# A change to a kernel

A Trainium2 kernel in raw Bass. Each change is traced through the code before it is run; then its result is given, and at the end why.

## The inputs

From the reference program:

~~~python
kernel_name = 'mk_conv_preact_d1_conv_nchw512_1f59f2'
_drawn_inputs = setup_inputs
def setup_inputs(seed: int = 0):
    np.random.seed(seed)
    _w = jnp.asarray
    def _rec_inputs():
        import jax
        import jax.numpy as jnp
        _gk = jax.random.key(seed)
        x = -8.268e-05 + 0.9999 * jax.random.normal(jax.random.fold_in(_gk, 1), (32, 512, 56, 56), jnp.float32)
        return x
    x = _rec_inputs()
    def _L0_conv_setup():
        import jax, jax.numpy as jnp
        import numpy as np
        key = jax.random.key(seed)
        ks = jax.random.split(key, 7)
        N, C_in, H, W = (32, 512, 56, 56)
        C_sq, C_e1, C_e3 = (64, 256, 256)
        return {'x': jax.random.normal(ks[0], (N, C_in, H, W), dtype=jnp.float32), 'squeeze_w': jax.random.normal(ks[1], (C_sq, C_in), dtype=jnp.float32) * 0.05, 'squeeze_b': jax.random.normal(ks[2], (C_sq,), dtype=jnp.float32) * 0.05, 'expand1x1_w': jax.random.normal(ks[3], (C_e1, C_sq), dtype=jnp.float32) * 0.05, 'expand1x1_b': jax.random.normal(ks[4], (C_e1,), dtype=jnp.float32) * 0.05, 'expand3x3_w': jax.random.normal(ks[5], (C_e3, C_sq, 3, 3), dtype=jnp.float32) * 0.05, 'expand3x3_b': jax.random.normal(ks[6], (C_e3,), dtype=jnp.float32) * 0.05}
    _L0_conv_all = _L0_conv_setup()
    _L0_conv_in = {k: v for k, v in _L0_conv_all.items() if k in ('squeeze_w', 'squeeze_b', 'expand1x1_w', 'expand1x1_b', 'expand3x3_w', 'expand3x3_b', )}
    del _L0_conv_all
    return {
        "x": x,
        "L0_conv_squeeze_w": _L0_conv_in["squeeze_w"],
        "L0_conv_squeeze_b": _L0_conv_in["squeeze_b"],
        "L0_conv_expand1x1_w": _L0_conv_in["expand1x1_w"],
        "L0_conv_expand1x1_b": _L0_conv_in["expand1x1_b"],
        "L0_conv_expand3x3_w": _L0_conv_in["expand3x3_w"],
        "L0_conv_expand3x3_b": _L0_conv_in["expand3x3_b"],
    }
def setup_inputs(seed=0):
    import zlib
    import numpy as np
    out = dict(_drawn_inputs(seed))
    spreads = {}
    factors = {'L0_conv_squeeze_b': 3.107, 'L0_conv_expand1x1_b': 2.802}
    for name, (base, spread) in spreads.items():
        noise = np.random.default_rng([zlib.crc32(name.encode()), seed]).standard_normal(out[name].shape)
        drawn = base * np.exp(spread * noise) if base else spread * noise
        out[name] = jnp.asarray(drawn.astype(out[name].dtype))
    for name, factor in factors.items():
        out[name] = (out[name] * factor).astype(out[name].dtype)
    return out
~~~

## The kernel

This version passes the check below.

~~~python
from contextlib import ExitStack
import concourse.bass as bass
from concourse import mybir
F32 = mybir.dt.float32
F32R = mybir.dt.float32r
U32 = mybir.dt.uint32
ALU = mybir.AluOpType
ACT = mybir.ActivationFunctionType
P = 128
EPS = 1e-5
GROUPS = 32
QUARTERS = 4
STATS_WIDTH = 6
NORM_STEPS = 19
def fire_kernel(nc, x, squeeze_w, squeeze_b, expand1_w, expand3_w, expand_b, group_mean, out):
    N, C, H, W = x.shape
    S = squeeze_b.shape[0]
    KC = C // P
    KS = 3
    E = expand1_w.shape[1]
    MC = E // P
    ROWS = H // QUARTERS
    HALF = ROWS // 2
    QC, HCOLS = ROWS * W, HALF * W
    PW = W + 2
    PAIRS = QUARTERS * 2 * MC
    assert 2 * S == P and C == 2 * E and N % 2 == 0 and N >= 6 and HCOLS <= 512 and HCOLS % 2 == 0
    TILES = [(0, False), (MC, True), (1, False), (MC + 1, True)]
    x_v = x.rearrange("n (k p) h w -> n p k (h w)", p=P)
    out_v = out.rearrange("n (k p) h w -> n p k (h w)", p=P)
    with ExitStack() as ctx:
        def sb(name, shape, dtype=F32):
            return ctx.enter_context(nc.sbuf_tensor(name, shape, dtype))
        def sem(name):
            return ctx.enter_context(nc.semaphore(name))
        images = [sb(f"image{b}", [P, KC, H * W]) for b in range(2)]
        parts = [sb(f"parts{b}", [P, H + 2, PW], F32R) for b in range(2)]
        beside = [sb(f"beside{b}", [P, H + 2, W], F32R) for b in range(2)]
        below = [sb(f"below{b}", [P, H, W], F32R) for b in range(2)]
        squeezed = [sb(f"squeezed{b}", [P, ROWS, W + 1]) for b in range(2)]
        w3_high = sb("w3_high", [P, KS, KS * E], F32R)
        w3_low_beside = sb("w3_low_beside", [P, KS, E], F32R)
        w3_low_below = sb("w3_low_below", [P, E], F32R)
        w3_low_last = sb("w3_low_last", [P, E], F32R)
        w1_high = sb("w1_high", [P, E], F32R)
        w1_low = sb("w1_low", [P, E], F32R)
        wsq_raw = sb("wsq_raw", [P, KC, P])
        wsq = sb("wsq", [P, KC, P])
        shift_terms = sb("shift_terms", [P, P])
        ones = sb("ones", [P, 1])
        averager = sb("averager", [P, P])
        sq_bias_raw = sb("sq_bias_raw", [P, 1])
        sq_bias = sb("sq_bias", [P, 1])
        e_bias = sb("e_bias", [P, KC])
        pieces = sb("pieces", [P, KC, 2 * QUARTERS, STATS_WIDTH])
        mean_var = sb("mean_var", [P, KC, 2])
        off_mean = sb("off_mean", [P, KC])
        off_square = sb("off_square", [P, KC])
        neg_mean = sb("neg_mean", [P, KC])
        inner_var = sb("inner_var", [P, KC])
        variance = sb("variance", [P, KC])
        std = sb("std", [P, KC])
        r0 = sb("r0", [P, KC])
        r0_square = sb("r0_square", [P, KC])
        r0_miss = sb("r0_miss", [P, KC])
        r0_fix = sb("r0_fix", [P, KC])
        rstd = sb("rstd", [P, KC])
        tile_banks = [ctx.enter_context(nc.psum_tensor(f"tile{b}", [P, 2, 512], F32)) for b in range(3)]
        TILE_BANKS = [0, 1, 0, 2]
        sq_banks = [ctx.enter_context(nc.psum_tensor(f"squeeze{b}", [P, 512], F32)) for b in range(2)]
        mean_ps = sq_banks[1][:, HCOLS:HCOLS + 2 * KC].rearrange("p (k t) -> p k t", t=2)
        spread_ps = sq_banks[1][:, HCOLS + 2 * KC:HCOLS + 3 * KC]
        shift_ps = sq_banks[1][:, HCOLS + 3 * KC:HCOLS + 3 * KC + 1]
        weights_landed = sem("weights_landed")
        consts_landed = sem("consts_landed")
        landed = [[sem(f"landed{b}_{q}") for q in range(QUARTERS)] for b in range(2)]
        landed_early = sem("landed_early")
        stored = [[sem(f"stored{b}_{q}") for q in range(QUARTERS)] for b in range(2)]
        ones_set = sem("ones_set")
        stored_last = sem("stored_last")
        borders_zeroed = sem("borders_zeroed")
        weights_high = sem("weights_high")
        weights_low = sem("weights_low")
        weights_ready = sem("weights_ready")
        pieces_done = sem("pieces_done")
        channels_done = sem("channels_done")
        mean_done = sem("mean_done")
        spread_done = sem("spread_done")
        norm_step = sem("norm_step")
        std_done = sem("std_done")
        shift_done = sem("shift_done")
        squeeze_done = sem("squeeze_done")
        squeezed_done = sem("squeezed_done")
        beside_done = sem("beside_done")
        parts_done = sem("parts_done")
        below_done = sem("below_done")
        tile_done = sem("tile_done")
        relu_done = sem("relu_done")
        added = sem("added")
        def wait(eng, semaphore, count):
            if not isinstance(count, int) or count > 0:
                eng.wait_ge(semaphore, count)
        def images_run(eng, period):
            period(0, 0, True, True, first=True)
            period(1, 1, True, True)
            with nc.Fori(1, N // 2 - 1, engines=bass.OrderedEngineSet([eng.engine]), hint_back_edge=True) as n:
                for b in range(2):
                    period(n * 2 + b, b, True, True)
            period(N - 2, 0, True, False)
            period(N - 1, 1, False, False)
        def quarter(b, q):
            return images[b][:, :, q * QC:(q + 1) * QC]
        w3_raw = quarter(1, QUARTERS - 1)[:, 0:KS, 0:KS * E]
        w1_raw = quarter(1, QUARTERS - 1)[:, KS, 0:E]
        block = ctx.enter_context(nc.Block())
        @block.sync
        def _(sp):
            def load(i, b, q):
                sp.dma_start(quarter(b, q), x_v[i, :, :, q * QC:(q + 1) * QC]).then_inc(landed[b][q], 16)
            for q in range(QUARTERS - 1):
                load(0, 0, q)
            for chunks, there in ((slice(0, KC // 2), landed_early), (slice(KC // 2, KC), landed[0][QUARTERS - 1])):
                sp.dma_start(quarter(0, QUARTERS - 1)[:, chunks, :],
                             x_v[0, :, chunks, (QUARTERS - 1) * QC:QUARTERS * QC]).then_inc(there, 16)
            sp.dma_start(wsq_raw[:, :, :], squeeze_w).then_inc(consts_landed, 16)
            sp.dma_start(e_bias[:, :], expand_b).then_inc(consts_landed, 16)
            sp.dma_start(averager[:, :], group_mean).then_inc(consts_landed, 16)
            for h in range(2):
                sp.dma_start(sq_bias_raw[h * S:(h + 1) * S], squeeze_b).then_inc(consts_landed, 16)
            for h in range(2):
                sp.dma_start(w3_raw[h * S:(h + 1) * S], expand3_w).then_inc(weights_landed, 16)
                sp.dma_start(w1_raw[h * S:(h + 1) * S], expand1_w).then_inc(weights_landed, 16)
            for q in range(QUARTERS):
                if q == QUARTERS - 1:
                    sp.wait_ge(weights_ready, 1)
                load(1, 1, q)
            def period(i, b, has_next, has_second, first=False):
                if has_second:
                    for q in range(QUARTERS):
                        wait(sp, stored[b][q], (i - b) * 8 + 16)
                        load(i + 2, b, q)
            images_run(sp, period)
            for b in range(2):
                for q in range(QUARTERS):
                    of_tiles = b == 1 and q == QUARTERS - 1
                    sp.wait_ge(stored[b][q], 16 * (N // 2 - of_tiles))
            sp.wait_ge(stored_last, 16 * len(TILES))
        @block.tensor
        def _(pe):
            def squeeze(i, b, q):
                bank = sq_banks[q % 2]
                wait(pe, squeezed_done, i * QUARTERS + q - 1)
                if q == 1:
                    wait(pe, norm_step, i * NORM_STEPS + NORM_STEPS)
                for k in range(KC):
                    for h in range(2):
                        last = pe.matmul(bank[h * S:(h + 1) * S, 0:HCOLS], wsq[:, k, 0:S],
                                         images[b][:, k, q * QC + h * HCOLS:q * QC + (h + 1) * HCOLS],
                                         start=k == 0, stop=k == KC - 1)
                last.then_inc(squeeze_done, 1)
            def group_means(i):
                wait(pe, channels_done, i * KC + KC)
                wait(pe, squeezed_done, i * QUARTERS)
                pe.matmul(mean_ps, averager[:, :], mean_var[:, :, :], start=True, stop=True).then_inc(mean_done, 1)
            def group_spread(i):
                wait(pe, norm_step, i * NORM_STEPS + 4)
                pe.matmul(spread_ps, averager[:, :], off_square[:, :], start=True, stop=True).then_inc(spread_done, 1)
            def bias_shift(i):
                wait(pe, norm_step, i * NORM_STEPS + 18)
                pe.matmul(shift_ps, shift_terms[:, :], ones[:, :], start=True, stop=True).then_inc(shift_done, 1)
            def passes(b, is3, m):
                cols = slice(m * P, (m + 1) * P)
                if not is3:
                    return [(w1_high[:, cols], parts[b], 1, 1), (w1_low[:, cols], parts[b], 1, 1)]
                high = [(w3_high[:, dy, dx * E + m * P:dx * E + (m + 1) * P], parts[b], dy, dx)
                        for dy in range(KS) for dx in range(KS)]
                low = [(w3_low_beside[:, dy, cols], beside[b], dy, 0) for dy in range(KS)]
                return high + low + [(w3_low_below[:, cols], below[b], 0, 0), (w3_low_last[:, cols], parts[b], 2, 2)]
            def tile(i, b, q, t):
                chunk, is3 = TILES[t]
                banks = tile_banks[TILE_BANKS[t]]
                wait(pe, added, i * PAIRS + 2 * MC * q + t - (3 if is3 else 1))
                todo = passes(b, is3, chunk % MC)
                for n, (w, layout, r, c) in enumerate(todo):
                    for h in range(2):
                        r0 = q * ROWS + h * HALF + r
                        last = pe.matmul(banks[:, h, 0:HCOLS], w, layout[:, r0:r0 + HALF, c:c + W],
                                         start=n == 0, stop=n == len(todo) - 1)
                last.then_inc(tile_done, 1)
            def period(i, b, has_next, has_second, first=False):
                for q in range(QUARTERS):
                    wait(pe, parts_done, i * QUARTERS + min(q + 2, QUARTERS))
                    wait(pe, below_done, i * QUARTERS + min(q + 2, QUARTERS))
                    tile(i, b, q, 0)
                    tile(i, b, q, 1)
                    if has_next and q == 2:
                        group_means(i + 1)
                    if has_next and q == 3:
                        bias_shift(i + 1)
                        squeeze(i + 1, 1 - b, 0)
                        squeeze(i + 1, 1 - b, 1)
                    tile(i, b, q, 2)
                    if has_next and q == 3:
                        squeeze(i + 1, 1 - b, 2)
                        squeeze(i + 1, 1 - b, 3)
                    tile(i, b, q, 3)
                    if has_next and q == 2:
                        group_spread(i + 1)
            pe.wait_ge(consts_landed, 5 * 16)
            group_means(0)
            group_spread(0)
            pe.wait_ge(ones_set, 1)
            bias_shift(0)
            for q in range(QUARTERS):
                squeeze(0, 0, q)
            pe.wait_ge(weights_ready, 1)
            images_run(pe, period)
        @block.scalar
        def _(act):
            def root(i):
                wait(act, norm_step, i * NORM_STEPS + 5)
                act.activation(std[:, :], variance[:, :], ACT.Sqrt).then_inc(std_done, 1)
            def unload_squeeze(i, b, q):
                to = squeezed[q % 2]
                wait(act, norm_step, i * NORM_STEPS + NORM_STEPS)
                wait(act, squeeze_done, i * QUARTERS + q + 1)
                wait(act, parts_done, i * QUARTERS + q - 1)
                wait(act, below_done, i * QUARTERS + q - 1)
                for h in range(2):
                    rows = slice(h * HALF, (h + 1) * HALF)
                    half = slice(h * S, (h + 1) * S)
                    src = sq_banks[q % 2][half, 0:HCOLS].rearrange("p (r c) -> p r c", c=W)
                    act.activation(to[0:S, rows, 1:W + 1], src, ACT.Relu, bias=sq_bias[half, :])
                    last = act.activation(to[S:P, rows, 0:W], src, ACT.Relu, bias=sq_bias[half, :])
                last.then_inc(squeezed_done, 1)
                act.wait_ge(squeezed_done, i * QUARTERS + q + 1)
                act.activation(below[b][S:P, q * ROWS:(q + 1) * ROWS, 0:W - 1],
                               to[S:P, :, 1:W], ACT.Copy).then_inc(below_done, 1)
            def relu(i, q, t):
                chunk = TILES[t][0]
                banks = tile_banks[TILE_BANKS[t]][:, :, 0:HCOLS]
                wait(act, tile_done, i * PAIRS + 2 * MC * q + t + 1)
                act.activation(banks, banks, ACT.Relu, bias=e_bias[:, chunk:chunk + 1]).then_inc(relu_done, 1)
            def store(i, b, q):
                wait(act, added, i * PAIRS + 2 * MC * (q + 1))
                act.dma_start(out_v[i, :, :, q * QC:(q + 1) * QC], quarter(b, q)).then_inc(stored[b][q], 16)
            def store_tile(i, b, q, t):
                chunk, cols = TILES[t][0], slice(q * QC, (q + 1) * QC)
                wait(act, added, i * PAIRS + 2 * MC * q + t + 1)
                act.dma_start(out_v[i, :, chunk, cols], images[b][:, chunk, cols]).then_inc(stored_last, 16)
            def period(i, b, has_next, has_second, first=False):
                for q in range(QUARTERS):
                    relu(i, q, 0)
                    if q > 0:
                        store(i, b, q - 1)
                    elif not first:
                        store(i - 1, 1 - b, QUARTERS - 1)
                    if not has_next and q == QUARTERS - 1:
                        for t in range(1, len(TILES)):
                            relu(i, q, t)
                            store_tile(i, b, q, t - 1)
                        store_tile(i, b, q, len(TILES) - 1)
                        break
                    relu(i, q, 1)
                    if has_next and q == 3:
                        unload_squeeze(i + 1, 1 - b, 0)
                        unload_squeeze(i + 1, 1 - b, 1)
                    relu(i, q, 2)
                    if has_next and q == 2:
                        root(i + 1)
                    if has_next and q == 3:
                        unload_squeeze(i + 1, 1 - b, 2)
                        unload_squeeze(i + 1, 1 - b, 3)
                    relu(i, q, 3)
            root(0)
            act.wait_ge(consts_landed, 5 * 16)
            act.wait_ge(borders_zeroed, 1)
            for q in range(QUARTERS):
                unload_squeeze(0, 0, q)
            images_run(act, period)
        @block.gpsimd
        def _(pool):
            for b in range(2):
                for tensor in (parts[b], beside[b]):
                    for row in (0, H + 1):
                        pool.memset(tensor[:, row, :].bitcast(U32), 0)
                for col in (0, PW - 1):
                    pool.memset(parts[b][:, 1:H + 1, col:col + 1].bitcast(U32), 0)
                pool.memset(below[b][:, :, W - 1:W].bitcast(U32), 0)
                pool.memset(below[b][:, 0, 0:W - 1].bitcast(U32), 0)
                pool.memset(squeezed[b][:, :, 0:1], 0.0)
                last = pool.memset(squeezed[b][:, :, W:W + 1], 0.0)
            last.then_inc(borders_zeroed, 1)
            pool.memset(ones[:, :], 1.0).then_inc(ones_set, 1)
            pool.wait_ge(weights_landed, 4 * 16)
            pool.tensor_copy(w3_high[:, :, :], w3_raw)
            pool.tensor_copy(w1_high[:, :], w1_raw).then_inc(weights_high, 1)
            def low(dst, raw, high):
                return pool.tensor_tensor(dst, raw, high.bitcast(F32), ALU.subtract)
            pool.wait_ge(weights_high, 1)
            for h in range(2):
                half = slice(h * S, (h + 1) * S)
                tap = slice(h * E, (h + 1) * E)
                low(w3_low_beside[half, :, :], w3_raw[half, :, tap], w3_high[half, :, tap])
                low(w3_low_below[half, :], w3_raw[half, h, 2 * E:], w3_high[half, h, 2 * E:]).then_inc(weights_low, 1)
                pool.wait_ge(weights_low, h + 1)
            low(w3_low_last[:, :], w3_raw[:, KS - 1, 2 * E:], w3_high[:, KS - 1, 2 * E:])
            low(w1_low[:, :], w1_raw, w1_high[:, :]).then_inc(weights_ready, 1)
        @block.vector
        def _(dve):
            def statistics(i, b, q, k):
                if k == 0:
                    wait(dve, landed[b][q], (i - b) * 8 + 16)
                    wait(dve, channels_done, i * KC)
                pieces_of(b, q, k)
            def pieces_of(b, q, k):
                for h in range(2):
                    cols = slice(q * QC + h * HCOLS, q * QC + (h + 1) * HCOLS)
                    dve.bn_stats(pieces[:, k, 2 * q + h, :], images[b][:, k, cols]).then_inc(pieces_done, 1)
            def pieces_wait(i):
                wait(dve, pieces_done, i * (2 * QUARTERS * KC) + 2 * QUARTERS * KC)
                wait(dve, mean_done, i)
            def channel_statistics(i):
                for k in range(KC):
                    dve.bn_aggr(mean_var[:, k, :], pieces[:, k, :, :]).then_inc(channels_done, 1)
            def step(i, n, instruction, then_wait=False):
                instruction.then_inc(norm_step, 1)
                if then_wait:
                    wait(dve, norm_step, i * NORM_STEPS + n)
            def norm_means(i):
                wait(dve, mean_done, i + 1)
                wait(dve, channels_done, i * KC + KC)
                step(i, 1, dve.tensor_tensor(off_mean[:, :], mean_var[:, :, 0], mean_ps[:, :, 0], ALU.subtract))
                step(i, 2, dve.tensor_scalar(neg_mean[:, :], mean_ps[:, :, 0], -1.0, None, ALU.mult))
                step(i, 3, dve.tensor_scalar(inner_var[:, :], mean_ps[:, :, 1], EPS, None, ALU.add), True)
                step(i, 4, dve.tensor_tensor(off_square[:, :], off_mean[:, :], off_mean[:, :], ALU.mult))
            def norm_variance(i):
                wait(dve, spread_done, i + 1)
                wait(dve, norm_step, i * NORM_STEPS + 4)
                step(i, 5, dve.tensor_tensor(variance[:, :], inner_var[:, :], spread_ps, ALU.add), True)
            def norm_weights(i):
                wait(dve, std_done, i + 1)
                step(i, 6, dve.reciprocal(r0[:, :], std[:, :]), True)
                step(i, 7, dve.tensor_tensor(r0_square[:, :], r0[:, :], r0[:, :], ALU.mult), True)
                step(i, 8, dve.tensor_tensor(r0_miss[:, :], r0_square[:, :], variance[:, :], ALU.mult), True)
                step(i, 9, dve.tensor_scalar(r0_fix[:, :], r0_miss[:, :], -0.5, 1.5, ALU.mult, ALU.add), True)
                step(i, 10, dve.tensor_tensor(rstd[:, :], r0[:, :], r0_fix[:, :], ALU.mult), True)
                wait(dve, squeeze_done, i * QUARTERS)
                for k in range(KC):
                    step(i, 11 + k, dve.tensor_scalar(wsq[:, k, :], wsq_raw[:, k, :], rstd[:, k:k + 1], None, ALU.mult))
            def norm_shift(i):
                wait(dve, norm_step, i * NORM_STEPS + 14)
                wait(dve, shift_done, i)
                step(i, 15, dve.tensor_scalar(shift_terms[:, :], wsq[:, 0, :], neg_mean[:, 0:1], None, ALU.mult), True)
                for k in range(1, KC):
                    step(i, 15 + k, dve.scalar_tensor_tensor(shift_terms[:, :], wsq[:, k, :], neg_mean[:, k:k + 1],
                                                             shift_terms[:, :], ALU.mult, ALU.add), True)
            def norm_bias(i):
                wait(dve, shift_done, i + 1)
                wait(dve, squeezed_done, i * QUARTERS)
                step(i, 19, dve.tensor_tensor(sq_bias[:, :], sq_bias_raw[:, :], shift_ps, ALU.add))
            def split(i, b, q):
                src = squeezed[q % 2]
                rows = slice(q * ROWS + 1, (q + 1) * ROWS + 1)
                wait(dve, squeezed_done, i * QUARTERS + q + 1)
                dve.tensor_copy(beside[b][:, rows, :], src[:, :, 0:W]).then_inc(beside_done, 1)
                dve.tensor_copy(parts[b][0:S, rows, 1:W + 1], src[0:S, :, 1:W + 1])
                n = ROWS if q < QUARTERS - 1 else ROWS - 1
                dve.tensor_copy(below[b][0:S, q * ROWS + 1:q * ROWS + 1 + n, 0:W - 1], src[0:S, 0:n, 2:W + 1])
                wait(dve, beside_done, i * QUARTERS + q + 1)
                dve.tensor_tensor(parts[b][S:P, rows, 1:W + 1], src[S:P, :, 0:W],
                                  beside[b][S:P, rows, :].bitcast(F32), ALU.subtract).then_inc(parts_done, 1)
            def add(i, b, q, t):
                chunk = TILES[t][0]
                res = images[b][:, chunk, q * QC:(q + 1) * QC].rearrange("p (h c) -> p h c", h=2)
                wait(dve, relu_done, i * PAIRS + 2 * MC * q + t + 1)
                dve.tensor_tensor(res, tile_banks[TILE_BANKS[t]][:, :, 0:HCOLS], res, ALU.add).then_inc(added, 1)
            def period(i, b, has_next, has_second, first=False):
                for q in range(QUARTERS):
                    for t in range(len(TILES)):
                        if has_next and (q, t) == (2, 0):
                            pieces_wait(i + 1)
                        if has_next and (q, t) == (2, 3):
                            norm_variance(i + 1)
                            norm_weights(i + 1)
                            norm_shift(i + 1)
                        if has_next and (q, t) == (3, 1):
                            norm_bias(i + 1)
                        add(i, b, q, t)
                        if has_next and (q, t) == (2, 0):
                            channel_statistics(i + 1)
                        if has_next and (q, t) == (2, 1):
                            norm_means(i + 1)
                        if first and q < 2:
                            statistics(1, 1, q, t)
                        if has_next and q < 2:
                            statistics(i + 1, 1 - b, q + 2, t)
                        if has_second and q >= 2:
                            statistics(i + 2, b, q - 2, t)
                        if has_next and (q, t) == (3, 1):
                            split(i + 1, 1 - b, 0)
                            split(i + 1, 1 - b, 1)
                        if has_next and (q, t) == (3, 2):
                            split(i + 1, 1 - b, 2)
                            split(i + 1, 1 - b, 3)
            for q in range(QUARTERS - 1):
                for k in range(KC):
                    statistics(0, 0, q, k)
            for k in range(KC):
                if k == 0:
                    dve.wait_ge(landed_early, 16)
                if k == KC // 2:
                    dve.wait_ge(landed[0][QUARTERS - 1], 16)
                pieces_of(0, QUARTERS - 1, k)
            pieces_wait(0)
            channel_statistics(0)
            norm_means(0)
            norm_variance(0)
            dve.wait_ge(consts_landed, 5 * 16)
            norm_weights(0)
            norm_shift(0)
            norm_bias(0)
            for q in range(QUARTERS):
                split(0, 0, q)
            images_run(dve, period)
def kernel(x, L0_conv_squeeze_w, L0_conv_squeeze_b, L0_conv_expand1x1_w, L0_conv_expand1x1_b,
           L0_conv_expand3x3_w, L0_conv_expand3x3_b):
    import numpy as np
    import concourse.bacc as bacc
    from concourse.bass_utils import run_bass_kernel_spmd
    x = np.ascontiguousarray(x)
    sq_w, w1, w3 = (np.asarray(a) for a in (L0_conv_squeeze_w, L0_conv_expand1x1_w, L0_conv_expand3x3_w))
    channels = x.shape[1]
    squeezed = sq_w.shape[0]
    per_group = channels // GROUPS
    same_group = np.kron(np.eye(P // per_group), np.ones((per_group, per_group)))
    bias = np.concatenate([np.asarray(L0_conv_expand1x1_b), np.asarray(L0_conv_expand3x3_b)])
    arrays = {
        "x": x,
        "squeeze_w": np.tile(sq_w.T.reshape(channels // P, P, squeezed).transpose(1, 0, 2), (1, 1, P // squeezed)),
        "squeeze_b": np.asarray(L0_conv_squeeze_b).reshape(squeezed, 1),
        "expand1_w": w1.T,
        "expand3_w": w3.transpose(1, 2, 3, 0).reshape(squeezed, w3.shape[2], -1),
        "expand_b": bias.reshape(channels // P, P).T,
        "group_mean": (same_group / per_group).astype(np.float32),
    }
    arrays = {name: np.ascontiguousarray(a) for name, a in arrays.items()}
    nc = bacc.Bacc("TRN2", target_bir_lowering=False, num_devices=1)
    args = [nc.dram_tensor(f"{name}_dram", a.shape, mybir.dt.from_np(a.dtype), kind="ExternalInput").ap()
            for name, a in arrays.items()]
    args.append(nc.dram_tensor("out_dram", x.shape, mybir.dt.from_np(x.dtype), kind="ExternalOutput").ap())
    fire_kernel(nc, *args)
    run = run_bass_kernel_spmd(nc, [{f"{name}_dram": a for name, a in arrays.items()}], core_ids=[0])
    return run.results[0]["out_dram"]
~~~

## The check

Each version is built for the chip and then run in the instruction-level simulator with its race detector on. The run must end, and the outputs must be finite and agree with the reference within bounds. A version can fail by a data race, a semaphore race, a deadlock, NaN or inf, wrong values, a read of memory that it has not written, or a refusal by the build. The simulator fills memory that was never written with NaN and refuses most reads of bytes that still belong to an earlier tile.

## Change 1, to the kernel above

~~~diff
--- before.py
+++ after.py
@@ -10,6 +10,7 @@
 EPS = 1e-5
 GROUPS = 32
 QUARTERS = 4
+BANDS = 7
 STATS_WIDTH = 6
 NORM_STEPS = 19
 def fire_kernel(nc, x, squeeze_w, squeeze_b, expand1_w, expand3_w, expand_b, group_mean, out):
@@ -23,8 +24,10 @@
     HALF = ROWS // 2
     QC, HCOLS = ROWS * W, HALF * W
     PW = W + 2
-    PAIRS = QUARTERS * 2 * MC
-    assert 2 * S == P and C == 2 * E and N % 2 == 0 and N >= 6 and HCOLS <= 512 and HCOLS % 2 == 0
+    BROWS = H // BANDS
+    BC = BROWS * W
+    PAIRS = BANDS * 2 * MC
+    assert 2 * S == P and C == 2 * E and N % 2 == 0 and N >= 6 and HCOLS + 3 * KC < 512 and BC <= 512 and BC % 2 == 0
     TILES = [(0, False), (MC, True), (1, False), (MC + 1, True)]
     x_v = x.rearrange("n (k p) h w -> n p k (h w)", p=P)
     out_v = out.rearrange("n (k p) h w -> n p k (h w)", p=P)
@@ -52,7 +55,7 @@
         sq_bias_raw = sb("sq_bias_raw", [P, 1])
         sq_bias = sb("sq_bias", [P, 1])
         e_bias = sb("e_bias", [P, KC])
-        pieces = sb("pieces", [P, KC, 2 * QUARTERS, STATS_WIDTH])
+        pieces = sb("pieces", [P, KC, BANDS, STATS_WIDTH])
         mean_var = sb("mean_var", [P, KC, 2])
         off_mean = sb("off_mean", [P, KC])
         off_square = sb("off_square", [P, KC])
@@ -65,17 +68,16 @@
         r0_miss = sb("r0_miss", [P, KC])
         r0_fix = sb("r0_fix", [P, KC])
         rstd = sb("rstd", [P, KC])
-        tile_banks = [ctx.enter_context(nc.psum_tensor(f"tile{b}", [P, 2, 512], F32)) for b in range(3)]
-        TILE_BANKS = [0, 1, 0, 2]
+        tile_banks = [ctx.enter_context(nc.psum_tensor(f"tile{t}", [P, 512], F32)) for t in range(len(TILES))]
         sq_banks = [ctx.enter_context(nc.psum_tensor(f"squeeze{b}", [P, 512], F32)) for b in range(2)]
         mean_ps = sq_banks[1][:, HCOLS:HCOLS + 2 * KC].rearrange("p (k t) -> p k t", t=2)
         spread_ps = sq_banks[1][:, HCOLS + 2 * KC:HCOLS + 3 * KC]
         shift_ps = sq_banks[1][:, HCOLS + 3 * KC:HCOLS + 3 * KC + 1]
         weights_landed = sem("weights_landed")
         consts_landed = sem("consts_landed")
-        landed = [[sem(f"landed{b}_{q}") for q in range(QUARTERS)] for b in range(2)]
+        landed = [[sem(f"landed{b}_{g}") for g in range(BANDS)] for b in range(2)]
         landed_early = sem("landed_early")
-        stored = [[sem(f"stored{b}_{q}") for q in range(QUARTERS)] for b in range(2)]
+        stored = [[sem(f"stored{b}_{g}") for g in range(BANDS)] for b in range(2)]
         ones_set = sem("ones_set")
         stored_last = sem("stored_last")
         borders_zeroed = sem("borders_zeroed")
@@ -108,20 +110,23 @@
                     period(n * 2 + b, b, True, True)
             period(N - 2, 0, True, False)
             period(N - 1, 1, False, False)
-        def quarter(b, q):
-            return images[b][:, :, q * QC:(q + 1) * QC]
-        w3_raw = quarter(1, QUARTERS - 1)[:, 0:KS, 0:KS * E]
-        w1_raw = quarter(1, QUARTERS - 1)[:, KS, 0:E]
+        def band(b, g):
+            return images[b][:, :, g * BC:(g + 1) * BC]
+        def quarters_for(g):
+            return min(QUARTERS, ((g + 1) * BROWS) // ROWS + 1)
+        w3_raw = images[1][:, 0:KS, H * W - KS * E:]
+        w1_raw = images[1][:, KS, H * W - E:]
+        STAGE_BAND = (H * W - KS * E) // BC
         block = ctx.enter_context(nc.Block())
         @block.sync
         def _(sp):
-            def load(i, b, q):
-                sp.dma_start(quarter(b, q), x_v[i, :, :, q * QC:(q + 1) * QC]).then_inc(landed[b][q], 16)
-            for q in range(QUARTERS - 1):
-                load(0, 0, q)
-            for chunks, there in ((slice(0, KC // 2), landed_early), (slice(KC // 2, KC), landed[0][QUARTERS - 1])):
-                sp.dma_start(quarter(0, QUARTERS - 1)[:, chunks, :],
-                             x_v[0, :, chunks, (QUARTERS - 1) * QC:QUARTERS * QC]).then_inc(there, 16)
+            def load(i, b, g):
+                sp.dma_start(band(b, g), x_v[i, :, :, g * BC:(g + 1) * BC]).then_inc(landed[b][g], 16)
+            for g in range(BANDS - 1):
+                load(0, 0, g)
+            for chunks, there in ((slice(0, KC // 2), landed_early), (slice(KC // 2, KC), landed[0][BANDS - 1])):
+                sp.dma_start(band(0, BANDS - 1)[:, chunks, :],
+                             x_v[0, :, chunks, (BANDS - 1) * BC:BANDS * BC]).then_inc(there, 16)
             sp.dma_start(wsq_raw[:, :, :], squeeze_w).then_inc(consts_landed, 16)
             sp.dma_start(e_bias[:, :], expand_b).then_inc(consts_landed, 16)
             sp.dma_start(averager[:, :], group_mean).then_inc(consts_landed, 16)
@@ -130,20 +135,20 @@
             for h in range(2):
                 sp.dma_start(w3_raw[h * S:(h + 1) * S], expand3_w).then_inc(weights_landed, 16)
                 sp.dma_start(w1_raw[h * S:(h + 1) * S], expand1_w).then_inc(weights_landed, 16)
-            for q in range(QUARTERS):
-                if q == QUARTERS - 1:
+            for g in range(BANDS):
+                if g == STAGE_BAND:
                     sp.wait_ge(weights_ready, 1)
-                load(1, 1, q)
+                load(1, 1, g)
             def period(i, b, has_next, has_second, first=False):
                 if has_second:
-                    for q in range(QUARTERS):
-                        wait(sp, stored[b][q], (i - b) * 8 + 16)
-                        load(i + 2, b, q)
+                    for g in range(BANDS):
+                        wait(sp, stored[b][g], (i - b) * 8 + 16)
+                        load(i + 2, b, g)
             images_run(sp, period)
             for b in range(2):
-                for q in range(QUARTERS):
-                    of_tiles = b == 1 and q == QUARTERS - 1
-                    sp.wait_ge(stored[b][q], 16 * (N // 2 - of_tiles))
+                for g in range(BANDS):
+                    of_tiles = b == 1 and g == BANDS - 1
+                    sp.wait_ge(stored[b][g], 16 * (N // 2 - of_tiles))
             sp.wait_ge(stored_last, 16 * len(TILES))
         @block.tensor
         def _(pe):
@@ -176,36 +181,30 @@
                         for dy in range(KS) for dx in range(KS)]
                 low = [(w3_low_beside[:, dy, cols], beside[b], dy, 0) for dy in range(KS)]
                 return high + low + [(w3_low_below[:, cols], below[b], 0, 0), (w3_low_last[:, cols], parts[b], 2, 2)]
-            def tile(i, b, q, t):
+            def tile(i, b, g, t):
                 chunk, is3 = TILES[t]
-                banks = tile_banks[TILE_BANKS[t]]
-                wait(pe, added, i * PAIRS + 2 * MC * q + t - (3 if is3 else 1))
+                bank = tile_banks[t]
+                wait(pe, added, i * PAIRS + 2 * MC * (g - 1) + t + 1)
                 todo = passes(b, is3, chunk % MC)
                 for n, (w, layout, r, c) in enumerate(todo):
-                    for h in range(2):
-                        r0 = q * ROWS + h * HALF + r
-                        last = pe.matmul(banks[:, h, 0:HCOLS], w, layout[:, r0:r0 + HALF, c:c + W],
-                                         start=n == 0, stop=n == len(todo) - 1)
+                    r0 = g * BROWS + r
+                    last = pe.matmul(bank[:, 0:BC], w, layout[:, r0:r0 + BROWS, c:c + W],
+                                     start=n == 0, stop=n == len(todo) - 1)
                 last.then_inc(tile_done, 1)
             def period(i, b, has_next, has_second, first=False):
-                for q in range(QUARTERS):
-                    wait(pe, parts_done, i * QUARTERS + min(q + 2, QUARTERS))
-                    wait(pe, below_done, i * QUARTERS + min(q + 2, QUARTERS))
-                    tile(i, b, q, 0)
-                    tile(i, b, q, 1)
-                    if has_next and q == 2:
-                        group_means(i + 1)
-                    if has_next and q == 3:
-                        bias_shift(i + 1)
-                        squeeze(i + 1, 1 - b, 0)
-                        squeeze(i + 1, 1 - b, 1)
-                    tile(i, b, q, 2)
-                    if has_next and q == 3:
-                        squeeze(i + 1, 1 - b, 2)
-                        squeeze(i + 1, 1 - b, 3)
-                    tile(i, b, q, 3)
-                    if has_next and q == 2:
-                        group_spread(i + 1)
+                for g in range(BANDS):
+                    wait(pe, parts_done, i * QUARTERS + quarters_for(g))
+                    wait(pe, below_done, i * QUARTERS + quarters_for(g))
+                    for t in range(len(TILES)):
+                        tile(i, b, g, t)
+                        if has_next and (g, t) == (4, 1):
+                            group_means(i + 1)
+                        if has_next and (g, t) == (4, 3):
+                            group_spread(i + 1)
+                        if has_next and (g, t) == (5, 3):
+                            bias_shift(i + 1)
+                        if has_next and g == BANDS - 1:
+                            squeeze(i + 1, 1 - b, t)
             pe.wait_ge(consts_landed, 5 * 16)
             group_means(0)
             group_spread(0)
@@ -236,42 +235,39 @@
                 act.wait_ge(squeezed_done, i * QUARTERS + q + 1)
                 act.activation(below[b][S:P, q * ROWS:(q + 1) * ROWS, 0:W - 1],
                                to[S:P, :, 1:W], ACT.Copy).then_inc(below_done, 1)
-            def relu(i, q, t):
+            def relu(i, g, t):
                 chunk = TILES[t][0]
-                banks = tile_banks[TILE_BANKS[t]][:, :, 0:HCOLS]
-                wait(act, tile_done, i * PAIRS + 2 * MC * q + t + 1)
-                act.activation(banks, banks, ACT.Relu, bias=e_bias[:, chunk:chunk + 1]).then_inc(relu_done, 1)
-            def store(i, b, q):
-                wait(act, added, i * PAIRS + 2 * MC * (q + 1))
-                act.dma_start(out_v[i, :, :, q * QC:(q + 1) * QC], quarter(b, q)).then_inc(stored[b][q], 16)
-            def store_tile(i, b, q, t):
-                chunk, cols = TILES[t][0], slice(q * QC, (q + 1) * QC)
-                wait(act, added, i * PAIRS + 2 * MC * q + t + 1)
+                bank = tile_banks[t][:, 0:BC]
+                wait(act, tile_done, i * PAIRS + 2 * MC * g + t + 1)
+                act.activation(bank, bank, ACT.Relu, bias=e_bias[:, chunk:chunk + 1]).then_inc(relu_done, 1)
+            def store(i, b, g):
+                wait(act, added, i * PAIRS + 2 * MC * (g + 1))
+                act.dma_start(out_v[i, :, :, g * BC:(g + 1) * BC], band(b, g)).then_inc(stored[b][g], 16)
+            def store_tile(i, b, g, t):
+                chunk, cols = TILES[t][0], slice(g * BC, (g + 1) * BC)
+                wait(act, added, i * PAIRS + 2 * MC * g + t + 1)
                 act.dma_start(out_v[i, :, chunk, cols], images[b][:, chunk, cols]).then_inc(stored_last, 16)
             def period(i, b, has_next, has_second, first=False):
-                for q in range(QUARTERS):
-                    relu(i, q, 0)
-                    if q > 0:
-                        store(i, b, q - 1)
+                for g in range(BANDS):
+                    relu(i, g, 0)
+                    if has_next and g == BANDS - 1:
+                        unload_squeeze(i + 1, 1 - b, 0)
+                    if g > 0:
+                        store(i, b, g - 1)
                     elif not first:
-                        store(i - 1, 1 - b, QUARTERS - 1)
-                    if not has_next and q == QUARTERS - 1:
+                        store(i - 1, 1 - b, BANDS - 1)
+                    if not has_next and g == BANDS - 1:
                         for t in range(1, len(TILES)):
-                            relu(i, q, t)
-                            store_tile(i, b, q, t - 1)
-                        store_tile(i, b, q, len(TILES) - 1)
+                            relu(i, g, t)
+                            store_tile(i, b, g, t - 1)
+                        store_tile(i, b, g, len(TILES) - 1)
                         break
-                    relu(i, q, 1)
-                    if has_next and q == 3:
-                        unload_squeeze(i + 1, 1 - b, 0)
-                        unload_squeeze(i + 1, 1 - b, 1)
-                    relu(i, q, 2)
-                    if has_next and q == 2:
-                        root(i + 1)
-                    if has_next and q == 3:
-                        unload_squeeze(i + 1, 1 - b, 2)
-                        unload_squeeze(i + 1, 1 - b, 3)
-                    relu(i, q, 3)
+                    for t in range(1, len(TILES)):
+                        relu(i, g, t)
+                        if has_next and g == BANDS - 1:
+                            unload_squeeze(i + 1, 1 - b, t)
+                        if has_next and (g, t) == (5, 1):
+                            root(i + 1)
             root(0)
             act.wait_ge(consts_landed, 5 * 16)
             act.wait_ge(borders_zeroed, 1)
@@ -308,17 +304,16 @@
             low(w1_low[:, :], w1_raw, w1_high[:, :]).then_inc(weights_ready, 1)
         @block.vector
         def _(dve):
-            def statistics(i, b, q, k):
+            def statistics(i, b, g, k):
                 if k == 0:
-                    wait(dve, landed[b][q], (i - b) * 8 + 16)
+                    wait(dve, landed[b][g], (i - b) * 8 + 16)
                     wait(dve, channels_done, i * KC)
-                pieces_of(b, q, k)
-            def pieces_of(b, q, k):
-                for h in range(2):
-                    cols = slice(q * QC + h * HCOLS, q * QC + (h + 1) * HCOLS)
-                    dve.bn_stats(pieces[:, k, 2 * q + h, :], images[b][:, k, cols]).then_inc(pieces_done, 1)
+                pieces_of(b, g, k)
+            def pieces_of(b, g, k):
+                cols = slice(g * BC, (g + 1) * BC)
+                dve.bn_stats(pieces[:, k, g, :], images[b][:, k, cols]).then_inc(pieces_done, 1)
             def pieces_wait(i):
-                wait(dve, pieces_done, i * (2 * QUARTERS * KC) + 2 * QUARTERS * KC)
+                wait(dve, pieces_done, i * (BANDS * KC) + BANDS * KC)
                 wait(dve, mean_done, i)
             def channel_statistics(i):
                 for k in range(KC):
@@ -370,48 +365,45 @@
                 wait(dve, beside_done, i * QUARTERS + q + 1)
                 dve.tensor_tensor(parts[b][S:P, rows, 1:W + 1], src[S:P, :, 0:W],
                                   beside[b][S:P, rows, :].bitcast(F32), ALU.subtract).then_inc(parts_done, 1)
-            def add(i, b, q, t):
+            def add(i, b, g, t):
                 chunk = TILES[t][0]
-                res = images[b][:, chunk, q * QC:(q + 1) * QC].rearrange("p (h c) -> p h c", h=2)
-                wait(dve, relu_done, i * PAIRS + 2 * MC * q + t + 1)
-                dve.tensor_tensor(res, tile_banks[TILE_BANKS[t]][:, :, 0:HCOLS], res, ALU.add).then_inc(added, 1)
+                res = images[b][:, chunk, g * BC:(g + 1) * BC]
+                wait(dve, relu_done, i * PAIRS + 2 * MC * g + t + 1)
+                dve.tensor_tensor(res, tile_banks[t][:, 0:BC], res, ALU.add).then_inc(added, 1)
             def period(i, b, has_next, has_second, first=False):
-                for q in range(QUARTERS):
+                for g in range(BANDS):
                     for t in range(len(TILES)):
-                        if has_next and (q, t) == (2, 0):
+                        if has_next and (g, t) == (4, 0):
                             pieces_wait(i + 1)
-                        if has_next and (q, t) == (2, 3):
+                        if has_next and (g, t) == (5, 0):
                             norm_variance(i + 1)
+                        if has_next and (g, t) == (5, 2):
                             norm_weights(i + 1)
                             norm_shift(i + 1)
-                        if has_next and (q, t) == (3, 1):
+                        add(i, b, g, t)
+                        if has_next and (g, t) == (4, 0):
+                            channel_statistics(i + 1)
+                        if has_next and (g, t) == (4, 1):
+                            norm_means(i + 1)
+                        if has_next and (g, t) == (5, 3):
                             norm_bias(i + 1)
-                        add(i, b, q, t)
-                        if has_next and (q, t) == (2, 0):
-                            channel_statistics(i + 1)
-                        if has_next and (q, t) == (2, 1):
-                            norm_means(i + 1)
-                        if first and q < 2:
-                            statistics(1, 1, q, t)
-                        if has_next and q < 2:
-                            statistics(i + 1, 1 - b, q + 2, t)
-                        if has_second and q >= 2:
-                            statistics(i + 2, b, q - 2, t)
-                        if has_next and (q, t) == (3, 1):
-                            split(i + 1, 1 - b, 0)
-                            split(i + 1, 1 - b, 1)
-                        if has_next and (q, t) == (3, 2):
-                            split(i + 1, 1 - b, 2)
-                            split(i + 1, 1 - b, 3)
-            for q in range(QUARTERS - 1):
+                        if first and g < 4:
+                            statistics(1, 1, g, t)
+                        if has_next and g < 3:
+                            statistics(i + 1, 1 - b, g + 4, t)
+                        if has_second and g >= 3:
+                            statistics(i + 2, b, g - 3, t)
+                        if has_next and g == BANDS - 1:
+                            split(i + 1, 1 - b, t)
+            for g in range(BANDS - 1):
                 for k in range(KC):
-                    statistics(0, 0, q, k)
+                    statistics(0, 0, g, k)
             for k in range(KC):
                 if k == 0:
                     dve.wait_ge(landed_early, 16)
                 if k == KC // 2:
-                    dve.wait_ge(landed[0][QUARTERS - 1], 16)
-                pieces_of(0, QUARTERS - 1, k)
+                    dve.wait_ge(landed[0][BANDS - 1], 16)
+                pieces_of(0, BANDS - 1, k)
             pieces_wait(0)
             channel_statistics(0)
             norm_means(0)
~~~

### Trace

1. The hunks in order.
- Constants: `BANDS = 7`. With H = W = 56, C = 512, E = 256: KC = 4, MC = 2, ROWS = 14, HCOLS = 392, `BROWS` = 8, `BC` = 448, `PAIRS` = 28.
- `pieces` becomes [P, 4, 7, 6].
- `tile_banks`: four tensors of [P, 512] replace three of two banks, and `TILE_BANKS` goes.
- `landed` and `stored`: seven semaphores per image buffer.
- `band`, `w3_raw`, `w1_raw`, `STAGE_BAND`: new indices for loads and weight staging; `quarters_for`: the quarter count in the tensor engine's waits.
- Sync: loads, stored waits and the final waits go by band.
- Tensor: `tile` fills one bank; the statistics matmuls move to (4,1), (4,3), (5,3), and squeezes to g = 6.
- Scalar: `relu`, `store`, `store_tile` by band; `root` moves to (5,1), unloads to g = 6.
- Vector: one `bn_stats` per band and chunk; `period` is rescheduled; the prologue goes by band.

2. PSUM and operands. Four tile banks plus two squeeze banks make 6 of 8. A tile is 448 fp32 columns, 1792 bytes, within a 2 KiB bank. The Trainium skill's PSUM page limits a matmul output to one bank, and this fits. The squeeze side still uses 392 columns, and `shift_ps` ends at 392 + 13 = 405. The assert holds: 404 < 512, 448 <= 512 and even. Operand legality gives no objection.

3. Staged weights. `w3_raw` starts at column 3136 - 768 = 2368, and 2368 // 448 = 5, so `STAGE_BAND` is 5. `w1_raw` starts at 2880, in band 6. Bands 0 to 4 of image 1 cover columns 0 to 2239, clear of both. The load of band 5 sits behind `sp.wait_ge(weights_ready, 1)`, and band 6 follows it on the same queue. Does anything else write those columns earlier? Only `load(1, 1, g)` does, so the staging is closed.

4. Tile inputs. For band g the 3x3 passes read padded rows 8g to 8g+9, so the last image row is 8g+8. `quarters_for` gives 1, 2, 2, 3, 3, 4, 4. For g = 2 the last row is 24, in quarter 1 (rows 14 to 27), count 2. For g = 4 it is row 40, in quarter 2 (rows 28 to 41), count 3. For g = 6 the last row is the zeroed border. `below` is read at rows 8g to 8g+7, covered by the same counts.

5. Bank reuse. `wait(pe, added, i * PAIRS + 2 * MC * (g - 1) + t + 1)` names add (g-1, t), the last reader of bank t. At i = 0, g = 0 the counts are -3 to 0, all skipped. At i = 1, g = 0, t = 0 it is 28 - 4 + 1 = 25, which is add (6,0) of image 0. The four banks turn over correctly.

6. The statistics schedule on the vector engine, which has to fill `pieces` for the next image, aggregate it, and only then reuse it for the image after. The prologue handles image 0: 28 increments of `pieces_done`, then `channel_statistics(0)`, so `channels_done` = 4.

First period: i = 0, b = 0, `has_next`, `has_second` and `first` all true.
- g = 0: `statistics(1, 1, 0, t)` and `statistics(1, 1, 4, t)`. The t = 0 calls wait for `channels_done` >= 1 * 4, which is met.
- g = 1: bands 1 and 5 of image 1. g = 2: bands 2 and 6.
- g = 3, t = 0: add, then `statistics(1, 1, 3, 0)` by `if first and g < 4`. Then `if has_second and g >= 3: statistics(i + 2, b, g - 3, t)` calls `statistics(2, 0, 0, 0)`.

7. What does that call wait for? With k = 0, `wait(dve, landed[b][g], (i - b) * 8 + 16)` asks for 32 on `landed[0][0]`. Can that come? `store(0, 0, 0)` is issued after `relu(0, 1, 0)` once `added` reaches 4, and sync then loads image 2's band 0, so 32 can be reached. The next line is `wait(dve, channels_done, i * KC)` with i = 2, which asks for 8.

8. Who raises `channels_done` to 8? Its one increment is `dve.bn_aggr(...).then_inc(channels_done, 1)` in `channel_statistics`. Image 0 gave 4. The next four belong to `channel_statistics(1)`, called under `if has_next and (g, t) == (4, 0)`, after the add of (4,0). That is later in the vector engine's own program than the wait at (3,0). No other engine increments this semaphore. The vector engine therefore stands at (3,0) with the value at 4, waiting for 8.

9. Could the order of calls differ from this reading? In the printed `period` the loop runs g outermost and t inside, with no statistics call deferred. The removed schedule had `channel_statistics(i + 1)` at (2,0) ahead of `statistics(i + 2, b, q - 2, t)` in the same iteration, so its first such wait followed the increments. The new threshold `g >= 3` lies one band before (4,0).

10. Consequence for the others. The vector engine never issues add (3,1), so `added` stops at 13. The tensor engine can finish band 3 and tile (4,0), which needs 13, then tile (4,1) needs 14 and stops. Scalar stops in turn: after `relu(0, 4, 0)`, `store(0, 0, 3)` needs 16. Sync waits at `stored[0][3]`. Nothing can free the vector engine.

11. Does a fault come before that? During first-period bands 0 to 3 the writes into `pieces` are slots 0 to 6 of image 1, after `channels_done` >= 4, so aggregation of image 0 is over. The image 1 reads wait for `landed[1][g]` >= 16. The stores wait for `added`. No race or bad value is met on the way. Were the wait absent, image 2's band 0 would overwrite slot 0 before image 1 is aggregated; the wait turns that conflict into a stop.

12. The rest, briefly. The norm chain is itself consistent: `group_means` after (4,1), spread after (4,3), variance at (5,0), root after `relu(5,1)`, weights at (5,2), shift after (5,3), with squeezes, unloads and splits alternating at g = 6. None of it is reached in the first period.

13. Weighing. The build has no evident reason to refuse, and the prologue and bands 0 to 2 run cleanly. The self-wait at (3,0) of the first period is certain on every schedule: `channels_done` is needed at 8, stands at 4, and only later instructions of the waiting engine raise it. The forecast is a deadlock.

Verdict before the run: it deadlocks (chance of passing: 2 in 100).

### Result

The version deadlocked.

~~~text
DeadlockException: Deadlock detected!
simulate(): machine quiescent with 43 timeline(s) still parked — deadlock:
  core 0 I-2337: parked on SemWait { wait: SyncWait { sync_type: semaphore, id: 151, ant_name: Some("added"), wait_mode: sem_ge_imm, wait_value: Some(16), wait_reg: None }, receive_overhead_ns: 4 }
  core 0 I-3369: parked on SemWait { wait: SyncWait { sync_type: semaphore, id: 138, ant_name: Some("channels_done"), wait_mode: sem_ge_imm, wait_value: Some(8), wait_reg: None }, receive_overhead_ns: 7 }
  core 0 I-422: parked on SemWait { wait: SyncWait { sync_type: semaphore, id: 151, ant_name: Some("added"), wait_mode: sem_ge_imm, wait_value: Some(14), wait_reg: None }, receive_overhead_ns: 29 }
[cut]
~~~

## Trying a fix

Steps 7 and 8 found this fault: I-3369 is the vector wait for `channels_done` 8. Step 10 gives the other printed waits: `added` 16 is scalar's `store(0, 0, 3)`, 14 is `tile(0, 0, 4, 1)`. Statistics of image `i + 2` must start at band 4.

~~~diff
--- before.py
+++ after.py
@@ -388,10 +388,10 @@
                         if has_next and (g, t) == (5, 3):
                             norm_bias(i + 1)
-                        if first and g < 4:
+                        if first and g < 3:
                             statistics(1, 1, g, t)
-                        if has_next and g < 3:
-                            statistics(i + 1, 1 - b, g + 4, t)
-                        if has_second and g >= 3:
-                            statistics(i + 2, b, g - 3, t)
+                        if has_next and g < 4:
+                            statistics(i + 1, 1 - b, g + 3, t)
+                        if has_second and g >= 4:
+                            statistics(i + 2, b, g - 4, t)
                         if has_next and g == BANDS - 1:
                             split(i + 1, 1 - b, t)
~~~

Bands 0 to 2 of image `i + 2` now follow `channel_statistics(i + 1)` at (4,0); bands 3 to 6 fill g = 0 to 3 of the next period. Each image still gets 28 increments before `pieces_wait`, the first period included. `landed[b][0]` can reach its count, since `store(i, b, 0)` follows `relu(i, 1, 0)`. The remaining risk is the norm chain and the alternating squeezes at g = 6, which the deadlock hid; their counts close on paper. Chance of passing: 90 in 100.

The patched version passed the check.

The run confirms that the vector engine's own wait was the fault and that the norm chain and the squeezes at g = 6 finish; the patched version was not run on a chip. The patch cures the fault. It gives up the statistics of image `i + 2` at band 3. "must start at band 4" is too strong: on paper, finishing image 1's band 3 at g = 2 and aggregating at (3,0) would also do.

## Why change 1 failed

The rule comes from the code: an engine cannot pass a wait that only its own later instructions satisfy. In the earlier passing kernel `channel_statistics(i + 1)` at (2,0) preceded the first `statistics(i + 2, ...)` in the same iteration. The Trainium skill's PSUM page calls the VectorE queue strict FIFO, so a chip would hang too (not run).

The trace in hindsight. Steps 7 and 8 decided it, with step 9 on the order of the calls, and they hold. The counts of step 10 recompute.

The failing run settles the hang but never reaches the later norm chain of step 12. The patched version leaves that chain as it was and runs it to the end.

To carry over. When a schedule is re-cut into different step counts, list for each engine every wait on a semaphore that the same engine increments, and check that its own earlier increments, together with any that other engines can make without its later instructions, reach the count. Here only the vector engine increments `channels_done`, so `channel_statistics(i + 1)` must come before the first `statistics(i + 2, ...)`.
